# A change to a kernel

A Trainium2 kernel in raw Bass for eight cores. Each change is traced through the code before it is run; then its result is given, and at the end why.

## The inputs

From the reference program:

~~~python
kernel_name = 'mk_adaln_d1_jaxref_1024_45a2c3'
~~~

The reference program's inputs, by name, type and shape, before any split over the cores:

~~~text
L0_attn_X: float32 [8, 2048, 1024]
L0_attn_Wq: float32 [1024, 1024]
L0_attn_Wk: float32 [1024, 1024]
L0_attn_Wv: float32 [1024, 1024]
L0_attn_W_G: float32 [1024, 1024]
L0_attn_W_O: float32 [1024, 1024]
L0_ffn_W1: float32 [1024, 4096]
L0_ffn_b1: float32 [4096]
L0_ffn_quantum_phases: float32 [4096]
L0_ffn_quantum_weights_real: float32 [4096]
L0_ffn_quantum_weights_imag: float32 [4096]
L0_ffn_W2: float32 [4096, 1024]
L0_ffn_b2: float32 [1024]
L0_c: float32 [8, 1024]
L0_wmod: float32 [1024, 6144]
~~~

## The kernel

This version passes the check below. Parts that the changes do not touch are left out, as marked.

~~~python
import numpy as np
import ml_dtypes
from contextlib import ExitStack
import concourse.bass as bass
import concourse.mybir as mybir
from concourse.bass_utils import run_bass_kernel_spmd
F32 = mybir.dt.float32
BF16 = mybir.dt.bfloat16
AF = mybir.ActivationFunctionType
ALU = mybir.AluOpType
AX = mybir.AxisListType
S, D, H, DH = 2048, 1024, 8, 128
# ... lines 13 to 19 left out
GAMMA_C = [float(g ** 128) for g in GAMMAS]
# ... lines 21 to 32 left out
STREAM = [("ca", dk) for dk in range(8)] + [("sa", dk) for dk in range(8)]
# ... lines 34 to 37 left out
ITEM = {key: i for i, key in enumerate(STREAM)}
MODSEG = {"sa": 0, "ca": 1, "ga": 2, "sb": 3, "cb": 4, "gb": 5}
COLUMN = {key: i for i, key in enumerate([(nm, k) for nm in ("ga", "sb", "cb", "gb") for k in range(8)])}
def stream_table():
    slot, nth, behind = [], [], {}
    count, last = [0] * 8, [None] * 8
# ... lines 44 to 50 left out
        last[s] = i
    return slot, nth, behind
def row_slot_table():
    place = {}
    for k in range(8):
        place[("ga", k)] = k
        place[("wo", k)] = k if k < 4 else k + 4
    for nm in ("sb", "cb"):
        for k in range(8):
            place[(nm, k)] = (0, 1, 8, 9)[k % 4]
    for k in range(8):
        place[("gb", k)] = (2, 3, 0, 1)[k % 4]
    table, count = {}, [0] * 12
    for key, slot in place.items():
# ... lines 65 to 70 stand in the diff
    return (first if j < 8 else second), (j % 8) // 4, j % 4
HT_STEP = [[], [], [], [], [], [], [0, 1, 2], [3, 4, 5, 6, 7]]
MOD_STEP = [[], [], [0], [1], [2, 3], [4], [5, 6], [7]]
def bank_table():
    order = [("hT", 0, dk) for dk in range(8)] + [("vg", 0, j) for j in range(16)]
    first = len(order)
    for t in range(NT):
        for j in range(16 if t > 0 else 0):
            order.append(("vg", t, j))
        for s in range(8):
            n = 8 * t + s
            order.append(("q", n))
# ... lines 83 to 87 left out
    for fk in range(32):
# ... lines 89 to 100 left out
    table, count = {}, [0] * 8
# ... lines 102 to 106 left out
def build_program():
# ... lines 108 to 113 left out
    Wo_h = nc.dram_tensor("L0_attn_W_O", [D, D], F32, kind="ExternalInput").ap()
# ... lines 115 to 117 left out
    b2_h = nc.dram_tensor("L0_ffn_b2", [1, D], F32, kind="ExternalInput").ap()
    c_h = nc.dram_tensor("c_row", [1, D], F32, kind="ExternalInput").ap()
    wmT_h = nc.dram_tensor("wmod_T", [6 * D, D], F32, kind="ExternalInput").ap()
# ... lines 121 to 124 left out
    x2_h = nc.dram_tensor("x2_scratch", [S, D], F32).ap()
    out_h = nc.dram_tensor("OUT", [S, D], F32, kind="ExternalOutput").ap()
    BASE = 16512
    def at(name, off, shape, dtype=F32):
        return nc.alloc_sbuf_tensor_at(name, shape, dtype, offset=BASE + off)
# ... lines 130 to 134 left out
    wo = at("wo", 65536, [128, 8, 1024], BF16)
    v_sb = at("v_sb", 81920, [128, 4, 1024], BF16)
    g_sb = at("g_sb", 90112, [128, 4, 1024], BF16)
    gT = [at(f"gT{i}", 98304 + 8192 * i, [128, 8, 512], BF16) for i in range(2)]
# ... lines 139 to 143 left out
    A = 131072
# ... lines 145 to 154 left out
    gated = [at(f"gated{i}", A + 27648 + 1024 * i, [128, 4, 128], BF16) for i in range(3)]
# ... lines 156 to 159 left out
    hpre = at("hpre", 172032, [128, 4, 1024], BF16)
    slots = [at("slot0", 180224, [128, 1024]), at("slot1", 184320, [128, 1024]),
             at("slot2", 122880, [128, 1024]), at("slot3", 126976, [128, 1024])]
    slots += [at(f"slot{4 + i}", A + 8192 + 4096 * i, [128, 1024]) for i in range(4)]
# ... lines 164 to 166 left out
    rows += [at(f"row{8 + i}", 172032 + 4096 * i, [128, 1024]) for i in range(2)]
    rows += [at(f"row{10 + i}", 163840 + 4096 * i, [128, 1024]) for i in range(2)]
# ... lines 169 to 175 stand in the diff
    ga = at("ga", 198656, [128, 1024])
    u_b = [at(f"u{i}", 202752 + 1024 * i, [128, 512], BF16) for i in range(2)]
    t_b = [at(f"t{i}", 204800 + 2048 * i, [128, 512]) for i in range(2)]
    C = 208896
    id_bf = at("id_bf_sb", C, [128, 128], BF16)
    ones = at("ones_sb", C + 256, [128, 128])
    vecs = at("vecs_sb", C + 768, [128, 128])
    cols = at("cols_sb", C + 2592, [128, 17])
    sa_c = at("sa_c", C + 1376, [128, 8])
    ca_c = at("ca_c", C + 1408, [128, 8])
    sb_c = at("sb_c", C + 1440, [128, 8])
    cb_c = at("cb_c", C + 1472, [128, 8])
# ... lines 188 to 191 left out
    keep = at("keep_sb", C + 2688, [128, 128])
    mvA = at("mvA", C + 1984, [128, 4, 2])
    stdA = at("stdA", C + 2016, [128, 4])
    rstdA = at("rstdA", C + 2048, [128, 4])
    st6w = at("st6w", C + 2080, [128, 2, 6])
    mv2 = at("mv2", C + 2144, [128, 16, 2])
    std2 = at("std2", C + 2272, [128, 16])
    rstd2 = at("rstd2", C + 2336, [128, 16])
    ss = at("ss", C + 2400, [128, 2, 4])
    gstd = at("gstd", C + 2432, [128, 2, 4])
    grs = at("grs", C + 2464, [128, 2, 4])
# ... lines 203 to 215 stand in the diff
            return ctx.enter_context(nc.semaphore(name))
        psum = [ctx.enter_context(nc.psum_tensor(f"pb{i}", [128, 512], F32)) for i in range(8)]
# ... lines 218 to 222 left out
        s_b2 = sem("s_b2_loaded")
# ... lines 224 to 226 left out
        s_x0 = [sem(f"s_x0_{c}_loaded") for c in range(4)]
# ... lines 228 to 231 left out
        s_ld = [sem(f"s_slot{i}_loaded") for i in range(8)]
        s_cons = sem("s_stream_item_used")
# ... lines 234 to 236 left out
        s_wvf = [sem(f"s_wvf{k}_loaded") for k in range(8)]
# ... lines 238 to 241 left out
        s_lr = [sem(f"s_row{i}_loaded") for i in range(12)]
# ... lines 243 to 248 left out
        s_v = sem("s_dve_chain")
# ... lines 250 to 258 left out
        s_wg = [sem(f"s_wg{k}_loaded") for k in range(8)]
        s_wqk = [sem(f"s_wqk_head{h}_loaded") for h in range(8)]
        s_w1 = [sem(f"s_w1q{q}_loaded") for q in range(4)]
        s_w2 = [sem(f"s_w2q{q}_loaded") for q in range(4)]
# ... lines 263 to 267 left out
        s_m3 = sem("s_m123_ready")
        s_m4 = sem("s_m4_ready")
        s_mb = sem("s_mb_cast")
        s_mp = sem("s_mp_cast")
        s_av = sem("s_av_mm")
# ... lines 273 to 286 stand in the diff
            b, u = banks[key]
            eng.wait_ge(s_full[b], u + 1)
        def wait_copied(eng, key):
            b, u = banks[key]
            eng.wait_ge(s_free[b], u + 1)
        def bank(key):
            return psum[banks[key][0]]
        def sem_full(key):
            return s_full[banks[key][0]]
        def sem_copied(key):
            return s_free[banks[key][0]]
# ... lines 298 to 303 stand in the diff
                    dst = slots[slot_of[i]]
                    if kind in MODSEG:
                        src = wmT_h[MODSEG[kind] * 1024 + k * 128:MODSEG[kind] * 1024 + (k + 1) * 128, :]
                    elif kind == "x":
# ... lines 308 to 314 stand in the diff
                    sync.dma_start(dst[:, :], src).then_inc(s_ld[slot_of[i]], 16)
                def res_load(n):
# ... lines 317 to 327 stand in the diff
                    if n < 32:
                        wait_copied(sync, ("wo", e // 8, e % 8))
                        dst = x2_h[rows, cs]
# ... lines 331 to 339 stand in the diff
                        last = ("x", 4 * tt + c) if tt < 4 else ("x2", 4 * (tt - 4) + c)
                        sync.wait_ge(s_cons, ITEM[last] + 1)
# ... lines 342 to 347 stand in the diff
                    sync.dma_start_transpose(
                        gT[(n // 8) % 2][:, n % 8, :].rearrange("p (c d) -> p c d", c=4),
                        gated[n % 3][:, :, :].rearrange("p c d -> p (c d)")).then_inc(s_gtr[n % 3], 16)
# ... lines 351 to 368 left out
                for n in range(3):
                    res_load(n)
# ... lines 371 to 373 left out
                    issue(("x", 8 + c))
                for n in range(2, 8):
# ... lines 376 to 381 stand in the diff
                        gated_transposed(6 + g)
                    res_store(g)
# ... lines 384 to 409 left out
                for t in range(NT):
# ... lines 411 to 413 left out
                    for m in range(8):
                        if t < 3 and m == 0:
# ... lines 416 to 423 stand in the diff
                    for dst, src in ((wq, Wq_h), (wk, Wk_h)):
                        gpsimd.dma_start(dst[:, h, :, :], src[h * 128:(h + 1) * 128, :]
                                         ).then_inc(s_wqk[h], 16)
                def centre_right(k):
                    gpsimd.wait_ge(s_vm, k + 1)
                    gpsimd.tensor_tensor(wv[:, k, 512:1024].rearrange("p (h d) -> p h d", h=4),
                                         wvf[k][:, 512:1024].rearrange("p (h d) -> p h d", h=4),
                                         vmean[:, k, 4:8].unsqueeze(2).to_broadcast([128, 4, 128]),
                                         ALU.add).then_inc(s_wvp, 1)
                def row_load(nm, k):
                    slot, _ = row_of[(nm, k)]
                    if nm in MODSEG:
                        src = wmT_h[MODSEG[nm] * 1024 + k * 128:MODSEG[nm] * 1024 + (k + 1) * 128, :]
                    else:
                        src = Wo_h[k * 128:(k + 1) * 128, :]
                    gpsimd.dma_start(rows[slot][:, :], src).then_inc(s_lr[slot], 16)
# ... lines 440 to 477 left out
                for k in range(2):
                    gpsimd.wait_ge(s_wod, WO_ORDER.index(k) + 1)
# ... lines 480 to 494 left out
                wait_full(gpsimd, ("wo", 1, 7))
# ... lines 496 to 502 left out
                    row_load("gb", k)
# ... lines 504 to 510 stand in the diff
                    w1_block(2, h)
                for h in range(8):
                    wait_full(gpsimd, ("w1", 0, h) if h > 0 else ("k", 31))
                    w1_block(3, h)
                gpsimd.wait_ge(s_gated, 32)
# ... lines 516 to 521 stand in the diff
                    w2_block(1, f)
                wait_full(gpsimd, ("wo", 3, 7))
# ... lines 524 to 529 left out
            def _(tensor):
                pos = [0]
# ... lines 532 to 538 left out
                def transposes_h(tt, dk):
                    p = take(("hT", tt, dk))
                    if dk == 0:
                        tensor.wait_ge(s_cons, ITEM[("x", 4 * tt + 3)] + 1)
                    for c in range(4):
                        mm = tensor.matmul(p[:, c * 128:(c + 1) * 128], hpre[:, c, dk * 128:(dk + 1) * 128],
                                           id_bf[:, :], start=True, stop=True)
                    mm.then_inc(sem_full(("hT", tt, dk)), 1)
                def first_transposes():
                    p = [take(("hT", 0, dk)) for dk in range(8)]
                    for c in range(4):
                        tensor.wait_ge(s_x0n, c + 1)
                        for dk in range(8):
# ... lines 552 to 554 left out
                            if c == 3:
                                mm.then_inc(sem_full(("hT", 0, dk)), 1)
                def first_g():
# ... lines 558 to 572 left out
                    for j in range(8):
# ... lines 574 to 577 left out
                        mm.then_inc(sem_full(("vg", 0, j)), 1)
                def first_v():
                    p = {}
                    for dk in range(8):
# ... lines 582 to 587 left out
                        for j in range(8, 16):
# ... lines 589 to 594 left out
                            if dk == 7:
                                mm.then_inc(sem_full(("vg", 0, j)), 1)
# ... lines 597 to 604 left out
                def vg(t, j):
# ... lines 606 to 617 left out
                    mm.then_inc(sem_full(("vg", t, j)), 1)
                def proj(name, wt, n):
# ... lines 620 to 623 left out
                    for dk in range(8):
                        mm = tensor.matmul(p[:, :], wt[:, h, dk, :], hT_of(t)[:, dk, :],
                                           start=(dk == 0), stop=(dk == 7))
                    mm.then_inc(sem_full((name, n)), 1)
                def skt(n):
# ... lines 629 to 638 left out
                    for c in range(4):
                        mm = tensor.matmul(psum[3][:, c * 128:(c + 1) * 128], k[:, c, :], q[:, c, :],
                                           start=True, stop=True)
                    mm.then_inc(s_sc, 1)
                    if n > 0:
                        tensor.wait_ge(s_ktm, n)
                    for c in range(4):
# ... lines 646 to 653 stand in the diff
                            wait_copied(tensor, ("vg", 0, j))
                    if n > 0:
                        if n <= 24:
                            tensor.wait_ge(s_m4, n)
                        else:
                            tensor.wait_ge(s_m3, n)
                    for c in range(4 if n < 24 else 3):
                        mm = tensor.matmul(psum[5][:, c * 128:(c + 1) * 128], ktm[n % 2][:, c, :],
                                           v_sb[:, c, h * 128:(h + 1) * 128], start=True, stop=True)
                    mm.then_inc(s_kv, 1)
                def av(n):
# ... lines 665 to 670 left out
                    if n >= 2:
                        tensor.wait_ge(s_gated, n - 1)
                    for c in range(4):
                        out = p[:, c * 128:(c + 1) * 128]
                        cross = t > 0 or c > 0
                        mm = tensor.matmul(out, abuf[n % 2][:, c, :], v_sb[:, c, h * 128:(h + 1) * 128],
                                           start=True, stop=not cross)
                        if cross:
                            st = mp[:, h, :] if c == 0 else mb[:, c - 1, :]
                            mm = tensor.matmul(out, qring[n % 3][:, c, :], st, start=False, stop=True)
                    mm.then_inc(s_av, 1)
                def out_proj(t, g):
# ... lines 683 to 690 stand in the diff
                        mm = tensor.matmul(p[:, :], gT[t % 2][:, h, c * 128:(c + 1) * 128],
                                           wo[:, h, half * 512:(half + 1) * 512],
                                           start=(h == 0), stop=(h == 7))
                    mm.then_inc(sem_full(("wo", t, g)), 1)
                def tail(t, j):
# ... lines 696 to 706 stand in the diff
                        mm = tensor.matmul(p[:, :], act[:, fk, c * 128:(c + 1) * 128],
                                           w2[fk // 8][:, fk % 8, half * 512:(half + 1) * 512],
                                           start=(first and fk == fks[0]), stop=(last and fk == fks[-1]))
                    return mm
                tensor.wait_ge(s_crow, 16)
                tensor.wait_ge(s_ones, 1)
                for half in range(2):
                    tensor.matmul(psum[6 + half][:, :], ones[0:1, :], c_row[:, half * 512:(half + 1) * 512],
# ... lines 715 to 720 left out
                for t in range(NT):
# ... lines 722 to 726 left out
                    for s in range(8):
                        n = 8 * t + s
                        proj("q", wq, n)
                        if s >= 2 and t > 0:
# ... lines 731 to 736 stand in the diff
                        if s >= 1:
                            kv(n - 1)
# ... lines 739 to 742 left out
                for t in range(NT):
                    for fk in range(32):
# ... lines 745 to 752 left out
                        for dk in range(8):
                            if fk == 0:
                                tensor.wait_ge(s_h2, 8 * (t + 2) + dk + 1)
                            mm = tensor.matmul(p[:, :], w1[q][:, dk, f * 128:(f + 1) * 128], hT0[:, dk, :],
                                               start=(dk == 0), stop=(dk == 7))
                        mm.then_inc(sem_full(("w1", t, fk)), 1)
                        if t == 0 and 10 <= fk < 18:
                            out_proj(3, fk - 10)
                            if fk == 17:
# ... lines 762 to 767 stand in the diff
                        down = []
                        for q in (0, 1):
# ... lines 770 to 775 left out
                        for m in range(8):
                            for q in (2, 3):
# ... lines 778 to 780 left out
                                mm = w2_part(down[m], m, range(8 * q, 8 * q + 8), False, q == 3)
                            mm.then_inc(sem_full(("w2", 0, m)), 1)
                    else:
                        for m in range(8):
                            p = take(("w2", t, m))
                            for q in range(4):
                                if m == 0:
# ... lines 788 to 794 stand in the diff
                    key = ("hT", tt, dk)
                    wait_full(scalar, key)
                    scalar.activation(hT_of(tt)[:, dk, :], bank(key)[:, :], AF.Identity,
                                      bias=sa_c[:, dk:dk + 1], scale=ca_c[:, dk:dk + 1]
                                      ).then_inc(sem_copied(key), 1)
                def modulate(tt, dk):
# ... lines 801 to 806 left out
                    scalar.activation(hT_of(tt)[:, dk, :], hT_of(tt)[:, dk, :], AF.Identity,
                                      bias=bi[:, dk:dk + 1], scale=sc[:, dk:dk + 1]).then_inc(s_h2, 1)
# ... lines 809 to 813 left out
                def first_modulate(dk):
                    scalar.wait_ge(s_cons, ITEM[("sa", dk)] + 1)
                    scalar.wait_ge(s_hc, dk + 1)
                    scalar.activation(hT0[:, dk, :], hT0[:, dk, :], AF.Identity,
                                      bias=sa_c[:, dk:dk + 1], scale=ca_c[:, dk:dk + 1]).then_inc(s_h0, 1)
# ... lines 819 to 829 left out
                def vg_copy(t, j):
                    w, half, c = vg_kind(t, j)
                    key = ("vg", t, j)
                    if t > 0 and j == 8:
                        scalar.wait_ge(s_gated, 8 * t)
                    wait_full(scalar, key)
                    dst = v_sb if w == "v" else g_sb
                    scalar.activation(dst[:, c, half * 512:(half + 1) * 512], bank(key)[:, :],
                                      AF.Copy if w == "v" else AF.Silu).then_inc(sem_copied(key), 1)
                def k_copy(n):
                    key = ("k", n)
# ... lines 841 to 846 stand in the diff
                                      scale=cols[:, n % 8:n % 8 + 1]).then_inc(s_ktm, 1)
                def squares(n):
                    p = psum[6 + n % 2]
# ... lines 850 to 855 left out
                    scalar.activation(gstd[:, n % 2, :], ss[:, n % 2, :], AF.Sqrt,
                                      bias=cols[:, 9 + n % 8:10 + n % 8], scale=1.0 / 128.0
                                      ).then_inc(s_gstd, 1)
                def m4_cast(n):
                    h = n % 8
                    scalar.wait_ge(s_m4, n + 1)
                    scalar.activation(mp[:, h, :], mst[:, h, :], AF.Copy, scale=GAMMA_C[h]
                                      ).then_inc(s_mp, 1)
                def m_cast(n):
                    scalar.wait_ge(s_m3, n + 1)
                    scalar.activation(mb[:, :, :], chain[n % 2][:, :, :], AF.Copy,
                                      scale=GAMMA_C[n % 8]).then_inc(s_mb, 1)
                def ln_std(b):
                    scalar.wait_ge(s_lnv, b)
                    scalar.activation(stdA[:, :], mvA[:, :, 1], AF.Sqrt, bias=cols[:, 8:9]
                                      ).then_inc(s_lns, 1)
                def ln2_std(t):
                    scalar.wait_ge(s_l2v, 4 * (t + 1))
                    scalar.activation(std2[:, 4 * t:4 * t + 4], mv2[:, 4 * t:4 * t + 4, 1], AF.Sqrt,
                                      bias=cols[:, 8:9]).then_inc(s_l2s, 1)
                def tail_before(t, j):
# ... lines 877 to 882 stand in the diff
                        squares(n0 + 6)
                        if t < 3:
                            m4_cast(n0 + 6)
                    elif j == 3:
                        squares(n0 + 7)
                        if t < 3:
                            m4_cast(n0 + 7)
# ... lines 890 to 895 stand in the diff
                scalar.dma_start(vecs[:, :], vec_h).then_inc(s_vecs, 16)
                scalar.dma_start(keep[:, :], cst_h["keep"]).then_inc(s_keep, 16)
                for half in range(2):
                    scalar.wait_ge(s_crm, half + 1)
                    scalar.activation(silu_r[:, half * 512:(half + 1) * 512], psum[6 + half][:, :], AF.Silu
                                      ).then_inc(s_silu, 1)
                scalar.wait_ge(s_cols, 16)
                for c in range(4):
                    scalar.wait_ge(s_x0v, c + 1)
                    scalar.activation(stdA[:, c:c + 1], mvA[:, c, 1:2], AF.Sqrt, bias=cols[:, 8:9]
# ... lines 906 to 922 left out
                for t in range(NT):
# ... lines 924 to 935 left out
                    for s in range(8):
# ... lines 937 to 942 stand in the diff
                            squares(n - 2)
                            if t < 3:
                                m4_cast(n - 2)
                        if t > 0:
# ... lines 947 to 952 stand in the diff
                            for dk in HT_STEP[s]:
# ... lines 954 to 958 left out
                for t in range(NT):
                    for fk in range(32):
# ... lines 961 to 968 left out
                        scalar.activation(u_b[n % 2][:, :], bank(key)[:, :], AF.Sin,
                                          bias=be_c[:, fk:fk + 1], scale=0.1).then_inc(s_sin, 1)
# ... lines 971 to 978 left out
            def _(vector):
# ... lines 980 to 984 left out
                def loaded(key):
                    i = ITEM[key]
                    vector.wait_ge(s_ld[slot_of[i]], 16 * (nth_of[i] + 1))
# ... lines 988 to 1018 left out
                def ln_stats(srcs, part=range(4)):
                    for c in part:
                        x = srcs(c)
                        vector.bn_stats(st6[:, c, 0, :], x[:, 0:512])
                        op = vector.bn_stats(st6[:, c, 1, :], x[:, 512:1024])
                    if 3 not in part:
                        return
                    after(op)
                    for c in range(4):
                        op = vector.bn_aggr(mvA[:, c, :], st6[:, c, :, :])
                    op.then_inc(s_lnv, 1)
                def ln_normalise(b, srcs, used, part=range(4)):
                    if 0 in part:
                        vector.wait_ge(s_lns, b)
                        after(vector.reciprocal(rstdA[:, :], stdA[:, :]))
                        if b <= 2:
                            wait_full(vector, ("hT", b - 1, 7))
                    for c in part:
                        if b == 3:
                            vector.wait_ge(s_tr[c], 16)
                        vector.tensor_scalar(hpre[:, c, :], srcs(c)[:, :], mvA[:, c, 0:1], rstdA[:, c:c + 1],
                                             ALU.subtract, ALU.mult).then_inc(used, 1)
# ... lines 1041 to 1043 left out
                def ln2_normalise(t, c):
# ... lines 1045 to 1047 left out
                    vector.tensor_scalar(hpre[:, c, :], x[:, :], mv2[:, i, 0:1], rstd2[:, i:i + 1],
                                         ALU.subtract, ALU.mult).then_inc(s_cons, 1)
# ... lines 1050 to 1055 left out
                def first_normalise(c):
                    vector.wait_ge(s_x0s, c + 1)
                    after(vector.reciprocal(rstdA[:, c:c + 1], stdA[:, c:c + 1]))
                    vector.tensor_scalar(hpre[:, c, :], x0[c][:, :], mvA[:, c, 0:1], rstdA[:, c:c + 1],
                                         ALU.subtract, ALU.mult).then_inc(s_x0n, 1)
                def first_column(name, dk, dst):
                    x = loaded((name, dk))
                    vector.scalar_tensor_tensor(x[:, :], x[:, :], 1.0, silu_r[:, :], ALU.mult, ALU.mult,
                                                accum_out=dst[:, dk:dk + 1]).then_inc(s_cons, 1)
                    vector.wait_ge(s_cons, ITEM[(name, dk)] + 1)
# ... lines 1066 to 1077 left out
                def mod_column(nm, k, dst):
                    x = row_loaded(nm, k)
                    vector.scalar_tensor_tensor(x[:, :], x[:, :], 1.0, silu_r[:, :], ALU.mult, ALU.mult,
                                                accum_out=dst[:, k:k + 1]).then_inc(s_col, 1)
                def clamp_column(nm, col, dg):
# ... lines 1083 to 1087 left out
                    vector.tensor_mul(dg[:, :, :], id_bf[:, :].unsqueeze(1).to_broadcast([128, 8, 128]),
                                      col[:, :].unsqueeze(2).to_broadcast([128, 8, 128])).then_inc(s_diag, 1)
                def wo_scale(k):
                    x = row_loaded("wo", k)
                    vector.tensor_mul(wo[:, k, :], x[:, :], ga[:, :]).then_inc(s_wod, 1)
                def wv_means(k):
# ... lines 1094 to 1097 left out
                    vector.tensor_scalar(mean, mean, -1.0 / 128.0, None, ALU.mult).then_inc(s_vm, 1)
# ... lines 1099 to 1110 left out
                def second_modulate(dk):
                    key = ("hT", 1, dk)
                    wait_full(vector, key)
                    vector.tensor_scalar(hT1[:, dk, :], bank(key)[:, :], ca_c[:, dk:dk + 1], sa_c[:, dk:dk + 1],
                                         ALU.mult, ALU.add).then_inc(sem_copied(key), 1)
# ... lines 1116 to 1128 left out
                def states(n):
# ... lines 1130 to 1136 left out
                    for c in range(4 if t < 3 else 3):
                        dst = ch[:, c, :] if c < 3 else mst[:, h, :]
# ... lines 1139 to 1141 left out
                        else:
                            src = mst[:, h, :] if c == 0 else ch[:, c - 1, :]
                            op = vector.scalar_tensor_tensor(dst, src, GAMMA_C[h], kv, ALU.mult, ALU.add)
                        if c < 2:
                            after(op)
                        elif c == 2:
                            op.then_inc(s_m3, 1)
                            if t < 3:
                                vector.wait_ge(s_m3, n + 1)
                        else:
                            op.then_inc(s_m4, 1)
                def gate(n):
# ... lines 1154 to 1161 stand in the diff
                                                         grs[:, n % 2, c:c + 1],
                                                         g_sb[:, c, h * 128:(h + 1) * 128],
                                                         ALU.mult, ALU.mult)
# ... lines 1165 to 1173 stand in the diff
                    if g % 2 == 1:
                        after(op)
                        vector.bn_aggr(mv2[:, 4 * t + g // 2, :], st6w[:, :, :]).then_inc(s_l2v, 1)
                def tail(t, j):
                    n0 = 8 * t
                    if j == 0:
                        mask(n0 + 7)
                        if t >= 1:
                            ln2_reciprocal(t - 1)
                    elif j == 1:
                        states(n0 + 7)
# ... lines 1185 to 1187 left out
                def from_stream(t):
                    return lambda c: loaded(("x", 4 * t + c))
                def in_slots(t):
                    return lambda c: slots[slot_of[ITEM[("x", 4 * t + c)]]]
# ... lines 1192 to 1215 left out
                for t in range(NT):
                    for j in range(16 if t > 0 else 0):
# ... lines 1218 to 1232 left out
                        if t == 2:
                            if j == 6:
# ... lines 1235 to 1237 left out
                                ln_normalise(3, in_slots(3), s_cons)
                        if t == 3 and j == 6:
# ... lines 1240 to 1245 left out
                                ln2_normalise(0, c)
                            for k in range(6):
# ... lines 1248 to 1253 stand in the diff
                            states(n - 1)
                        if s >= 2:
# ... lines 1256 to 1269 stand in the diff
                            mod_column("cb", s // 2, cb_c)
                        if t == 3 and s in (1, 3):
                            mod_column("gb", 6 + s // 2, gb_c)
                for t in range(NT):
                    if t == 2:
                        ln2_reciprocal(3)
                    for fk in range(32):
# ... lines 1277 to 1279 left out
                        tb = t_b[n % 2]
# ... lines 1281 to 1283 left out
                        vector.scalar_tensor_tensor(tb[:, :], u_b[n % 2][:, :], ap_c[:, fk:fk + 1],
                                                    bank(key)[:, :], ALU.mult, ALU.add
                                                    ).then_inc(sem_copied(key), 1)
                        wait_copied(vector, key)
                        vector.tensor_scalar(act[:, fk, :], tb[:, :], b1_c[:, fk:fk + 1], 0.0,
                                             ALU.add, ALU.max).then_inc(s_act, 1)
                        if t == 0 and 10 <= fk < 18:
                            residual(3, fk - 10)
                        if t == 0 and fk == 4:
# ... lines 1293 to 1299 stand in the diff
                        if 1 <= t < 3 and fk in (20, 22, 24, 26):
                            ln2_normalise(t + 1, (fk - 20) // 2)
# ... lines 1302 to 1311 stand in the diff
                        wait_copied(vector, key)
                        vector.tensor_add(xr[:, :], xr[:, :], tb[:, :]).then_inc(s_outr, 1)
# ... lines 1314 to 1348 left out
~~~

## The check

Each version is built for the chip and then run in the instruction-level simulator with its race detector on. The run must end, and the outputs must be finite and agree with the reference within bounds. A version can fail by a data race, a semaphore race, a deadlock, NaN or inf, wrong values, a read of memory that it has not written, or a refusal by the build. The simulator fills memory that was never written with NaN and refuses most reads of bytes that still belong to an earlier tile. The race detector takes semaphore waits and drains, with what follows from them, as order. Queue order serves between TensorE's matmuls and transposes, except in the row-tile case below; on another engine it does not order a compute instruction's write after an earlier compute instruction's read, whatever the distance. It also counts as data races, when nothing orders them, two engines on one PSUM bank and 32-partition quadrant, reads included; two matmuls from different row tiles of one tiling mode into one bank and quadrant; and two Pool instructions in which different Q7 cores both read or both write the same 16 partitions, the cores being counted from each operand's start partition. A wait on an engine's compute instruction covers its earlier compute instructions. Most reads of SBUF or PSUM bytes last written under another tensor's name are refused, padding included.

## Change 1, to the kernel above

~~~diff
--- before.py
+++ after.py
@@ -65,6 +65,11 @@
         table[key] = (slot, count[slot])
         count[slot] += 1
     return table
+def xres_table():
+    place = [n % 5 if n < 32 else (n - 32) % 3 for n in range(64)]
+    return place, [place[:n].count(place[n]) for n in range(64)]
+GT_BY_PE = [n for n in range(32) if n // 8 in (0, 3)]
+GT_BY_DMA = [n for n in range(32) if n not in GT_BY_PE]
 WO_ORDER = (4, 5, 0, 1, 2, 3, 6, 7)
 def vg_kind(t, j):
     first, second = ("g", "v") if t == 0 else ("v", "g")
@@ -169,7 +174,7 @@
     wvf = [at(f"wvf{k}", 65536 + 4096 * k if k < 4 else 98304 + 4096 * (k - 4), [128, 1024])
            for k in range(8)]
     diag = [at("diag0", 77824, [128, 8, 128]), at("diag1", 194560, [128, 8, 128])]
-    xres = [at(f"xres{i}", 188416 + 2048 * i, [128, 512]) for i in range(3)]
+    xres = [at(f"xres{i}", 188416 + 2048 * i if i < 3 else 192512 + 2048 * i, [128, 512]) for i in range(5)]
     quant = at("quant", 188416, [128, 6, 96])
     gb = at("gb", 194560, [128, 1024])
     gbb2 = at("gbb2", 198656, [128, 1024])
@@ -203,13 +208,15 @@
     vmean = at("vmean", A + 31744, [128, 8, 8])
     gb_c = at("gb_c", C + 2496, [128, 8])
     sgn_c = at("sgn_c", C + 2528, [128, 8])
-    dummy = at("dummy", C + 2560, [128, 2])
+    dummy = at("dummy", C + 2560, [128, 8])
+    nmrA = dummy[:, 4:8]
     b1_c = vecs[:, 0:32]
     hbuf = [hT0, hT1]
     def hT_of(tt):
         return hbuf[tt % 2] if tt < 4 else hT0
     slot_of, nth_of, behind = stream_table()
     row_of = row_slot_table()
+    xr_of, xr_nth = xres_table()
     banks, order = bank_table()
     with ExitStack() as ctx:
         def sem(name):
@@ -273,14 +280,17 @@
         s_gsq = sem("s_gn_squares")
         s_gstd = sem("s_gn_std")
         s_gated = sem("s_gated_ready")
-        s_xl = [sem(f"s_xres{i}_loaded") for i in range(3)]
-        s_st = [sem(f"s_xres{i}_stored") for i in range(3)]
+        s_xl = [sem(f"s_xres{i}_loaded") for i in range(5)]
+        s_st = [sem(f"s_xres{i}_stored") for i in range(5)]
+        s_nmr = sem("s_ln_offset_ready")
         s_l2v = sem("s_ln2_var_ready")
         s_l2s = sem("s_ln2_std_ready")
         s_sin = sem("s_sin_ready")
         s_act = sem("s_act_ready")
         s_outr = sem("s_out_ready")
         s_tr = [sem(f"s_hpre{c}_transposed") for c in range(4)]
+        s_gtp = sem("s_gated_transposed_mm")
+        s_gtc = sem("s_gated_transposed_copied")
         s_gtr = [sem(f"s_gated{i}_transposed") for i in range(3)]
         s_h2 = sem("s_h_modulated_in_place")
         def wait_full(eng, key):
@@ -298,6 +308,8 @@
         with nc.Block("blk") as blk:
             @blk.sync
             def _(sync):
+                def stored(n):
+                    sync.wait_ge(s_st[xr_of[n]], 16 * (xr_nth[n] + 1))
                 def issue(key):
                     kind, k = key
                     i = ITEM[key]
@@ -308,7 +320,7 @@
                         src = X_h[k * 128:(k + 1) * 128, :]
                     else:
                         for e in (2 * k, 2 * k + 1):
-                            sync.wait_ge(s_st[e % 3], 16 * (e // 3 + 1))
+                            stored(e)
                         src = x2_h[k * 128:(k + 1) * 128, :]
                     if i in behind:
                         sync.wait_ge(s_cons, behind[i] + 1)
@@ -317,11 +329,11 @@
                     e = n % 32
                     rows, cs = slice((e // 2) * 128, (e // 2 + 1) * 128), slice((e % 2) * 512, (e % 2 + 1) * 512)
                     if n >= 32:
-                        sync.wait_ge(s_st[e % 3], 16 * (e // 3 + 1))
+                        stored(e)
                         src = x2_h[rows, cs]
                     else:
                         src = X_h[rows, cs]
-                    sync.dma_start(xres[n % 3][:, :], src).then_inc(s_xl[n % 3], 16)
+                    sync.dma_start(xres[xr_of[n]][:, :], src).then_inc(s_xl[xr_of[n]], 16)
                 def res_store(n):
                     e = n % 32
                     rows, cs = slice((e // 2) * 128, (e // 2 + 1) * 128), slice((e % 2) * 512, (e % 2 + 1) * 512)
@@ -331,9 +343,18 @@
                     else:
                         sync.wait_ge(s_outr, e + 1)
                         dst = out_h[rows, cs]
-                    sync.dma_start(dst, xres[n % 3][:, :]).then_inc(s_st[n % 3], 16)
-                    if 3 <= n + 2 < 64:
-                        sync.wait_ge(s_st[(n - 1) % 3], 16 * ((n - 1) // 3 + 1))
+                    sync.dma_start(dst, xres[xr_of[n]][:, :]).then_inc(s_st[xr_of[n]], 16)
+                    if 5 <= n + 3 < 32:
+                        stored(n - 2)
+                        res_load(n + 3)
+                    elif n == 31:
+                        for m in (30, 31, 27):
+                            stored(m)
+                        sync.wait_ge(s_l2v, 16)
+                        for m in range(32, 35):
+                            res_load(m)
+                    elif 35 <= n + 2 < 64:
+                        stored(n - 1)
                         res_load(n + 2)
                 def transposed(tt):
                     for c in range(4):
@@ -342,6 +363,8 @@
                         sync.dma_start_transpose(hT_of(tt)[:, :, c * 128:(c + 1) * 128], hpre[:, c, :]
                                                  ).then_inc(s_tr[c], 16)
                 def gated_transposed(n):
+                    if n not in GT_BY_DMA:
+                        return
                     sync.wait_ge(s_gated, n + 1)
                     if n % 8 == 0 and n >= 16:
                         wait_full(sync, ("wo", n // 8 - 2, 7))
@@ -376,6 +399,8 @@
                     gated_transposed(n)
                 wait_full(sync, ("k", 7))
                 sync.wait_ge(s_wod, 8)
+                for n in (3, 4):
+                    res_load(n)
                 transposed(2)
                 for g in range(8):
                     if g >= 2:
@@ -416,8 +441,8 @@
                             wait_full(sync, ("w1", t, 31))
                             transposed(5 + t)
                         res_store(32 + 8 * t + m)
-                for i in range(3):
-                    sync.wait_ge(s_st[i], 16 * len(range(i, 64, 3)))
+                for n in range(61, 64):
+                    stored(n)
             @blk.gpsimd
             def _(gpsimd):
                 def head_weights(h):
@@ -504,7 +529,6 @@
                 for dk in range(8):
                     wait_full(gpsimd, ("vg", 3, 7 + dk))
                     w1_block(0, dk)
-                gpsimd.dma_start(gbb2[:, :], b2_h.to_broadcast([128, D])).then_inc(s_b2, 16)
                 for h in range(8):
                     wait_full(gpsimd, ("q", 24 + h))
                     w1_block(1, h)
@@ -516,6 +540,10 @@
                 for f in range(8):
                     wait_full(gpsimd, ("w1", 0, f + 8))
                     w2_block(0, f)
+                for n in (28, 29):
+                    gpsimd.wait_ge(s_st[xr_of[n]], 16 * (xr_nth[n] + 1))
+                wait_copied(gpsimd, ("wo", 3, 6))
+                gpsimd.dma_start(gbb2[:, :], b2_h.to_broadcast([128, D])).then_inc(s_b2, 16)
                 gpsimd.wait_ge(s_cons, ITEM[("x2", 7)] + 1)
                 for f in range(8):
                     wait_full(gpsimd, ("w1", 0, f + 16))
@@ -646,8 +674,25 @@
                         mm = tensor.matmul(psum[4][:, c * 128:(c + 1) * 128], k[:, c, :], id_bf[:, :],
                                            start=True, stop=True)
                     mm.then_inc(s_ktp, 1)
+                moved = [0]
+                def gt(n):
+                    tensor.wait_ge(s_gated, n + 1)
+                    if moved[0] > 0:
+                        tensor.wait_ge(s_gtc, moved[0])
+                    moved[0] += 1
+                    last = min(n + 1, 8 * (n // 8) + 7)
+                    if n < 24:
+                        tensor.wait_ge(s_m4, last + 1)
+                    else:
+                        tensor.wait_ge(s_m3, last + 1)
+                    for c in range(4):
+                        mm = tensor.matmul(psum[5][:, c * 128:(c + 1) * 128], gated[n % 3][:, c, :], id_bf[:, :],
+                                           start=True, stop=True)
+                    mm.then_inc(s_gtp, 1)
                 def kv(n):
                     h = n % 8
+                    if moved[0] > 0:
+                        tensor.wait_ge(s_gtc, moved[0])
                     tensor.wait_ge(s_ktm, n + 1)
                     if n == 0:
                         for j in range(8, 16):
@@ -683,8 +728,12 @@
                     c, half = g // 2, g % 2
                     p = take(("wo", t, g))
                     if g == 0:
-                        for i in range(3):
-                            tensor.wait_ge(s_gtr[i], 16 * len(range(i, 8 * t + 8, 3)))
+                        if 8 * t in GT_BY_PE:
+                            tensor.wait_ge(s_gtc, GT_BY_PE.index(8 * t + 7) + 1)
+                        else:
+                            for i in range(3):
+                                tensor.wait_ge(s_gtr[i], 16 * len([n for n in GT_BY_DMA
+                                                                   if n % 3 == i and n < 8 * t + 8]))
                         if t == 0:
                             tensor.wait_ge(s_wod, 8)
                     for h in range(8):
@@ -696,11 +745,17 @@
                     n0 = 8 * t
                     if j == 0:
                         skt(n0 + 7)
+                        if n0 in GT_BY_PE:
+                            gt(n0 + 5)
                     elif j == 1:
                         av(n0 + 6)
                         kv(n0 + 7)
                     elif j == 3:
                         av(n0 + 7)
+                        if n0 in GT_BY_PE:
+                            gt(n0 + 6)
+                    elif j == 6 and n0 in GT_BY_PE:
+                        gt(n0 + 7)
                 def w2_part(p, m, fks, first, last):
                     c, half = m // 2, m % 2
                     for fk in fks:
@@ -731,6 +786,8 @@
                             av(n - 2)
                         if s >= 1:
                             skt(n - 1)
+                        if s >= 3 and n in GT_BY_PE:
+                            gt(n - 3)
                         proj("k", wk, n)
                         if s >= 2 and t == 0:
                             av(n - 2)
@@ -762,6 +819,7 @@
                                 tensor.wait_ge(s_mask, 32)
                                 tensor.wait_ge(s_ktm, 32)
                                 tensor.wait_ge(s_m3, 32)
+                                tensor.wait_ge(s_gtc, len(GT_BY_PE))
                                 tensor.wait_ge(s_gated, 32)
                                 tensor.wait_ge(s_rowc, 4)
                     if t == 0:
@@ -788,7 +846,7 @@
                                     tensor.wait_ge(s_act, 32 * t + 8 * q + 8)
                                 mm = w2_part(p, m, range(8 * q, 8 * q + 8), q == 0, q == 3)
                             mm.then_inc(sem_full(("w2", t, m)), 1)
-                assert pos[0] == len(order)
+                assert pos[0] == len(order) and moved[0] == len(GT_BY_PE)
             @blk.scalar
             def _(scalar):
                 def hT_copy(tt, dk):
@@ -841,6 +899,9 @@
                     wait_full(scalar, key)
                     scalar.activation(kring[n % 2][:, :, :], bank(key)[:, :], AF.Copy
                                       ).then_inc(sem_copied(key), 1)
+                def gt_copy(n):
+                    scalar.wait_ge(s_gtp, GT_BY_PE.index(n) + 1)
+                    scalar.activation(gT[(n // 8) % 2][:, n % 8, :], psum[5][:, :], AF.Copy).then_inc(s_gtc, 1)
                 def ktm_copy(n):
                     scalar.wait_ge(s_ktp, n + 1)
                     scalar.activation(ktm[n % 2][:, :, :], psum[4][:, :], AF.Copy,
@@ -877,6 +938,8 @@
                     n0 = 8 * t
                     if j == 0:
                         ktm_copy(n0 + 7)
+                        if n0 in GT_BY_PE:
+                            gt_copy(n0 + 5)
                         if t >= 1:
                             ln2_std(t - 1)
                     elif j == 1:
@@ -890,6 +953,8 @@
                 def tail_behind(t, j):
                     if j == 1:
                         m_cast(8 * t + 7)
+                    if j in (3, 6) and 8 * t in GT_BY_PE:
+                        gt_copy(8 * t + 5 + j // 3)
                 scalar.dma_start(c_row[:, :], c_h).then_inc(s_crow, 16)
                 scalar.dma_start(cols[:, :], cst_h["cols"]).then_inc(s_cols, 16)
                 scalar.dma_start(id_bf[:, :], cst_h["id_bf"]).then_inc(s_id, 16)
@@ -937,6 +1002,8 @@
                         n = 8 * t + s
                         if s >= 1:
                             ktm_copy(n - 1)
+                        if s >= 3 and n in GT_BY_PE:
+                            gt_copy(n - 3)
                         if t == 0:
                             k_copy(n)
                         if s >= 2:
@@ -947,6 +1014,13 @@
                             k_copy(n)
                         if t == 0 and s == 4:
                             ln_std(1)
+                        if t == 0 and s == 5:
+                            scalar.wait_ge(s_nmr, 1)
+                            scalar.wait_ge(s_cons, ITEM[("x", 5)] + 1)
+                            for c in (2, 3):
+                                scalar.activation(hpre[:, c, :], slots[slot_of[ITEM[("x", 4 + c)]]][:, :],
+                                                  AF.Identity, bias=nmrA[:, c:c + 1], scale=rstdA[:, c:c + 1]
+                                                  ).then_inc(s_cons, 1)
                         if s >= 1:
                             m_cast(n - 1)
                         if t == 0:
@@ -1154,8 +1228,11 @@
                     h = n % 8
                     vector.wait_ge(s_gstd, n + 1)
                     after(vector.reciprocal(grs[:, n % 2, :], gstd[:, n % 2, :]))
-                    if n >= 3:
-                        vector.wait_ge(s_gtr[n % 3], 16 * (n // 3))
+                    if n >= 3 and n - 3 in GT_BY_PE:
+                        vector.wait_ge(s_gtp, GT_BY_PE.index(n - 3) + 1)
+                    elif n >= 3:
+                        vector.wait_ge(s_gtr[n % 3], 16 * len([m for m in GT_BY_DMA
+                                                               if m % 3 == n % 3 and m < n]))
                     for c in range(4):
                         op = vector.scalar_tensor_tensor(gated[n % 3][:, c, :],
                                                          psum[6 + n % 2][:, c * 128:(c + 1) * 128],
@@ -1165,9 +1242,9 @@
                     op.then_inc(s_gated, 1)
                 def residual(t, g):
                     key, n = ("wo", t, g), 8 * t + g
-                    xr = xres[n % 3]
+                    xr = xres[xr_of[n]]
                     wait_full(vector, key)
-                    vector.wait_ge(s_xl[n % 3], 16 * (n // 3 + 1))
+                    vector.wait_ge(s_xl[xr_of[n]], 16 * (xr_nth[n] + 1))
                     vector.tensor_add(xr[:, :], bank(key)[:, :], xr[:, :]).then_inc(sem_copied(key), 1)
                     wait_copied(vector, key)
                     op = vector.bn_stats(st6w[:, g % 2, :], xr[:, :])
@@ -1248,6 +1325,12 @@
                                 mod_column("gb", k, gb_c)
                     for s in range(8):
                         n = 8 * t + s
+                        if t == 0 and 1 <= s <= 4:
+                            ln_stats(from_stream(1), [s - 1])
+                        if t == 0 and s == 5:
+                            ln_normalise(1, in_slots(1), s_cons, [0, 1])
+                            vector.scalar_tensor_tensor(nmrA, mvA[:, :, 0], -1.0, rstdA[:, :],
+                                                        ALU.mult, ALU.mult).then_inc(s_nmr, 1)
                         q_copy(n)
                         if s >= 1:
                             mask(n - 1)
@@ -1256,14 +1339,10 @@
                             gate(n - 2)
                         if t > 0:
                             residual(t - 1, s)
-                        if t == 0 and 1 <= s <= 3:
-                            ln_stats(from_stream(1), ([0], [1], [2, 3])[s - 1])
                         if t == 0:
                             for dk in HT_STEP[s]:
                                 if dk % 2 == 1:
                                     second_modulate(dk)
-                        if t == 0 and 4 <= s <= 5:
-                            ln_normalise(1, in_slots(1), s_cons, ([0, 1], [2, 3])[s - 4])
                         if t == 1 and s % 2 == 1:
                             mod_column("sb", s // 2, sb_c)
                         if t == 2 and s % 2 == 1:
@@ -1293,7 +1372,7 @@
                             clamp_column("gb", gb_c, diag[1])
                         if t == 0 and 5 <= fk < 9:
                             ln2_normalise(1, fk - 5)
-                        if t == 0 and fk == 20:
+                        if t == 0 and fk == 27:
                             vector.wait_ge(s_b2, 16)
                             vector.wait_ge(s_rowc, 4)
                             vector.tensor_mul(gbb2[:, :], gbb2[:, :], gb[:, :]).then_inc(s_gbb2, 1)
@@ -1302,10 +1381,10 @@
                     for m in range(8):
                         key, e = ("w2", t, m), 8 * t + m
                         n, cs = 32 + e, slice((m % 2) * 512, (m % 2 + 1) * 512)
-                        tb, xr = t_b[m % 2], xres[n % 3]
+                        tb, xr = t_b[m % 2], xres[xr_of[n]]
                         if e == 0:
                             vector.wait_ge(s_gbb2, 1)
-                        vector.wait_ge(s_xl[n % 3], 16 * (n // 3 + 1))
+                        vector.wait_ge(s_xl[xr_of[n]], 16 * (xr_nth[n] + 1))
                         after(vector.tensor_add(xr[:, :], xr[:, :], gbb2[:, cs]))
                         wait_full(vector, key)
                         vector.tensor_mul(tb[:, :], bank(key)[:, :], gb[:, cs]).then_inc(sem_copied(key), 1)
~~~

### Trace

1. The diff in order:
 - `xres_table`, `GT_BY_PE` (0..7, 24..31) and `GT_BY_DMA` (8..23).
 - `xres` grows to 5; `dummy` widens to 8 columns, with `nmrA` in columns 4..7.
 - Semaphores `s_xl`, `s_st` x5, `s_nmr`, `s_gtp`, `s_gtc`.
 - Sync: `stored`, new load/store cadence, `gated_transposed` skips PE items, `res_load(3)`, `(4)` after `s_wod`, new final wait.
 - Pool: the `gbb2` load moves later.
 - Tensor: `gt` into `psum[5]`, an extra wait in `kv`, new waits in `out_proj`, tail calls, the fk 17 wait, the assert.
 - Scalar: `gt_copy`, and half of the tile-1 normalise.
 - Vector: `gate` wait, residual indices, moved LN of tile 1, `gbb2` product at fk 27.

2. Addresses. xres0..2 are at 188416, 190464 and 192512. For i=3, 192512+6144=198656; for i=4, 200704, ending at 202752. These two cover exactly `ga` and `gbb2`. `dummy` spans C+2560 to C+2592, where `cols` starts, and `sgn_c` ends at C+2560. No new byte touches a neighbour in the printed list.

3. Can xres3 overwrite `ga` while it is read? The printed reader is `wo_scale`, which ends in `.then_inc(s_wod, 1)`, eight times. Sync has `sync.wait_ge(s_wod, 8)` directly before the loads of 3 and 4. Closed.

4. Residual ring. Store 2 runs `stored(0)` and loads 5 into slot 0; store 15 runs `stored(13)` and loads 18 into slot 3; store 28 runs `stored(26)` and loads 31 into slot 1. The vector `bn_stats` of n-2 also reads the slot, but sync has passed `wait_copied` on item n, a later vector instruction, which covers it. Stores 29 and 30 load nothing. Store 31 waits on 30, 31 and 27 (the last users of slots 0, 1, 2) and on `s_l2v` 16, covering the final `bn_stats`, then loads 32..34. Store 33 waits on 32 and loads 35 into slot 0; store 61 loads 63.

5. Counts. Slots 0 and 1 carry seven early items each, slots 2, 3 and 4 six. Item 32 therefore has nth 7 and its load is awaited at 128. Item 28 has nth 5, so `stored(28)` is 96. The final waits on 61, 62, 63 fall in slots 2, 0, 1; slots 3 and 4 were already waited for by Pool through 28 and 29. Each slot has one DMA in flight per semaphore.

6. Does the `gbb2` load hit xres3/4? Their last users are 28 and 29. Pool waits for both stores and for `("wo", 3, 6)` copied, a vector instruction behind the `bn_stats` of 29. The consumer at fk 27 waits `s_b2`. Residual (3,6) comes at fk 16, so Pool's wait needs nothing from fk 27. Ordered, with no cycle visible.

7. The transpose itself: `gated[n % 3][:, c, :]` as stationary and `id_bf` as moving give [d, token], four blocks of 128 fp32 columns filling bank 5. This agrees with the DMA layout of `gT`. The Trainium skill's PSUM page says TensorE writes only PSUM, and ScalarE may read it; both operands are legal.

8. Is bank 5 free when `gt` writes? At step s, `gt(n-3)` comes before `kv(n-1)`, so the last state product issued is kv(n-2), which is `last` = (n-3)+1. For gt(0) at n=3 the wait is `s_m4` 2, the end of states(1). In the tail, gt(5) needs `s_m4` 7; gt(6) and gt(7) need 8, after kv(7) at j 1. For n >= 24 only three chunks exist and `s_m3` is their last read. The next `kv` waits `s_gtc` for all transposes moved, and each `gt` waits for the previous copy. At fk 17 `s_gtc` 16 protects later use of the bank.

9. Could these waits form a ring? At step s the tensor needs gate(n-3) and states(n-2), both in vector step s-1, and gate(n-3) needs squares(n-3) from scalar step s-1. Scalar step s runs `ktm_copy(n-1)`, then `gt_copy(n-3)`; the tensor issues skt(n-1), then gt(n-3), then kv(n-1). Each wait points backwards. In the tail, scalar copies gt(5) at j 0, before kv(7) at j 1; it copies gt(6) and gt(7) behind j 3 and j 6. The callers of the tails and the vector gates inside them are left out; a missing tensor call would trip the new assert.

10. `gated` reuse. gate(3)..gate(10) wait `s_gtp` of n-3; gate(8) needs gt(5), issued in tail j 0. gate(11) counts m=8 only, so 16; gate(26) counts 8, 11, 14, 17, 20, 23, so 96; gate(27) returns to `s_gtp` with gt(24), whose index is 8. Counts agree.

11. `gT` reuse. gT1 for t=3 was read by out_proj(1); gt(24) lies behind it on TensorE and `s_gtp` orders the scalar copy after it. DMA item 16 waits for ("wo",0,7). `out_proj` waits `s_gtc` 8 at t=0, 16 at t=3; at t=1 the DMA counts are 3, 2, 3. The earlier wvf bytes were consumed upstream of the v products.

12. Tile-1 normalise. Vector steps 1..4 take statistics for c 0..3, so `s_lnv` rises at step 4, where scalar runs `ln_std(1)`. Step 5 normalises c 0, 1, writes `nmrA` and raises `s_nmr`. Scalar waits that and ("x",5), then writes c 2, 3. rstdA, the slots' loads and the old hpre reads (hT 0,7) are all carried through `s_nmr`. The affine form is x*rstd - mean*rstd, the same value.

13. Does `s_cons` now race, having two incrementing engines? Scalar's two follow vector's x5. Vector's next printed source is `ln_normalise(2)`, which waits for ("hT",1,7); those transposes wait for x7 counted. So the increments stay ordered. The rstdA rewrite precedes that wait, but it follows `s_lns` 2, a later scalar instruction than the reads. Could `dummy[:, :]` be used whole elsewhere? Those lines are left out; no printed line does so.

14. Nothing found fails. The riskiest new access is `gt` writing bank 5 between state products, closed by the `s_m4`/`s_m3` wait and by `tensor.wait_ge(s_gtc, moved[0])` in `kv`. The remaining doubt lies in the unseen tail callers and uses of `dummy`. The forecast is that the version passes.

Verdict before the run: it passes the check (chance of passing: 80 in 100).

### Result

The version passed the check. It also gave the right result on a Trainium2 chip.

## Why change 1 passed

A near version failed with a data race:

~~~text
RaceCondition: Single-core race (core 0)
WRITE(xres1_121) without proper synchronization with prior op READ(xres1_121) which is DVE instruction #669, but this WRITE is only synchronized with DVE instructions through #668. The current op is SDMA packets on HWDGE queue of SP (qSPDynamicHW) engines 0,1,2,3,4,5,6,7,8,9,10,11,12,13,14,15 (#141 on engine 0).
Prior Instruction I-8558 : DVE BNStats out=[dt.float32@st6w_149_set+6:[[12, 128], [1, 6]]] in=[dt.float32@xres1_121_set:[[512, 128], [1, 512]]]  update:S[s_dve_chain]++1
[cut]
~~~

From that version to this one:

~~~diff
--- before.py
+++ after.py
@@ -351,4 +351,5 @@
                         for m in (30, 31, 27):
                             stored(m)
+                        sync.wait_ge(s_l2v, 16)
                         for m in range(32, 35):
                             res_load(m)
~~~

The place most easily broken is the refill of `xres1` after store 31. Item 31 sits in slot 1 (31 % 5), and so does item 33 ((33 - 32) % 3), loaded by `for m in range(32, 35): res_load(m)`.

The load waits on `stored(m)`. Store 31 itself waited through `wait_copied(sync, ("wo", e // 8, e % 8))`, which `vector.tensor_add` raises. `vector.bn_stats(st6w[:, g % 2, :], xr[:, :])` reads the slot after that add, so the store's completion says nothing about it.

The near version's message shows this: the load writing `xres1` is ordered only through DVE #668, and the BNStats reading it is #669. The writer is the load of 33: the repair adds a wait only ahead of loads 32 to 34, and of these only 33 goes to slot 1. The reader is then item 31, the last before it in that slot, and the `st6w` offset of 6 in the message fits its odd `g`.

`sync.wait_ge(s_l2v, 16)` closes it. `s_l2v` rises once per odd `g`, four times per tile, so 16 is the `bn_aggr` of residual (3,7), issued behind `after(op)` on that `bn_stats`. The rule, that a wait on an engine's compute instruction covers its earlier compute instructions, is the check's.

Items 27 and 30 need no extra wait: their `bn_stats` precede the add of item 31. In the steady cadence `stored(n - 2)` runs after the wait for item n's add, a later vector instruction.

The trace in hindsight. Step 4 decided it: it named the final `bn_stats` and closed it with "`s_l2v` 16, covering the final `bn_stats`", the line the near version lacks.

Step 13 is false in "Vector's next printed source is `ln_normalise(2)`": the calls printed are `ln_normalise(1, in_slots(1), s_cons, [0, 1])` and `ln_normalise(3, in_slots(3), s_cons)`; only the function's `if b <= 2` text covers b = 2, and its call is left out.

Step 11's "consumed upstream of the v products" for the `wvf` bytes, and steps 9 and 14 on the tail callers and `dummy`, rested on left-out lines; the pass settles these for the check.

To carry over. When a buffer ring is re-indexed so that its last item is followed by an immediate refill, check that the refill waits for every reader of the slot, including one issued after the instruction whose semaphore released the store.
